# A change to a kernel

A Trainium2 kernel in raw Bass. Each change is traced through the code before it is run; then its result is given, and at the end why.

## The inputs

From the reference program:

~~~python
kernel_name = 'mk_xattn_ffn_d2_seqx_r8_758b27'
~~~

The reference program's inputs, by name, type and shape:

~~~text
x: float32 [32, 64, 512]
ctx_4096: float32 [32, 64, 512]
L0_ffn_lora_A: float32 [8, 16, 512]
L0_ffn_lora_B: float32 [8, 512, 16]
L0_ffn_W: float32 [512, 512]
L0_ffn_bias: float32 [512]
L0_ffn_lora_weights: float32 [8]
L1_xattn_Wq: float32 [512, 512]
L1_xattn_bq: float32 [512]
L1_xattn_Wk: float32 [512, 128]
L1_xattn_bk: float32 [128]
L1_xattn_Wv: float32 [512, 128]
L1_xattn_bv: float32 [128]
L1_xattn_Wo: float32 [512, 512]
L1_xattn_bo: float32 [512]
L1_ffn_gate_w: float32 [512, 8]
L1_ffn_up_w: float32 [512, 1024]
L1_ffn_down_w: float32 [1024, 512]
L1_ffn_fc1_w: float32 [512, 256]
L1_ffn_fc2_w: float32 [256, 512]
L1_ffn_expert_w: float32 [256, 256]
L1_ffn_ln_gamma: float32 [512]
L1_ffn_ln_beta: float32 [512]
~~~

## The kernel

This version passes the check below. Parts that the changes do not touch are left out, as marked.

~~~python
from contextlib import ExitStack
import concourse.bass as bass
import numpy as np
from concourse import mybir
ALU = mybir.AluOpType
ACT = mybir.ActivationFunctionType
AX = mybir.AxisListType
F32 = mybir.dt.float32
F32R = mybir.dt.float32r
BF16 = mybir.dt.bfloat16
P = 128
BATCHES, SEQ, D = 32, 64, 512
TOKENS = BATCHES * SEQ
NT = TOKENS // P
DC = D // P
TOP = 8
ADAPT, RANK = 8, 16
LORA_SCALE = 32 / RANK
NKV, GROUPS, HD = 8, 4, 16
KVW = NKV * HD
PAIRS = NKV // 2
PART = NKV // 2
INNER, LAT, EXPERTS = 1024, 256, 8
IC = INNER // P
EPS = 1e-5
PIECE = 1024
WARM = 5
HALF = D // 2
# ... lines 29 to 33 left out
SMALL = SEL0 + PAIRS * P
STACK = 2 * HD
GUARD = 3 * STACK
def transform(n, inputs, swapped):
    h = n // 2
    m = np.zeros((inputs, n))
    s = np.arange(inputs)
    for f in range(h + 1):
        m[:, f] = np.cos(2 * np.pi * ((f * s) % n) / n)
    for f in range(1, h):
        m[:, h + f] = -np.sin(2 * np.pi * ((f * s) % n) / n)
    return np.roll(m, h, axis=1) if swapped else m
def inverse(n, outputs, swapped, sign=0):
    h = n // 2
    m = np.zeros((n, outputs))
    s = np.arange(outputs)
    for f in range(h + 1):
        weight = (1.0 if f in (0, h) else 2.0) / n
        angle = 2 * np.pi * ((f * s) % n) / n
        if not swapped:
# ... lines 54 to 56 left out
        elif 0 < f < h:
            m[f], m[h + f] = sign * weight * np.sin(angle), -sign * weight * np.sin(angle)
    return m
def constants():
    dft = np.zeros((P, DFT))
    ends = lambda m: np.concatenate([m[:SEQ - 1], m[SEQ - 1:].sum(0, keepdims=True)])
    small = np.zeros((P, SMALL))
    for b in range(2):
        rows = slice(SEQ * b, SEQ * b + SEQ)
        plain = transform(SEQ, SEQ, False)
        dft[rows, Q0:Q0 + P] = np.concatenate([plain, plain], axis=1)
        dft[rows, K0:K0 + P] = np.concatenate([plain, transform(SEQ, SEQ, True)], axis=1)
        dft[rows, V0:V0 + P] = ends(transform(2 * SEQ, 2 * SEQ - 1, False))
        dft[rows, W0:W0 + P] = transform(2 * SEQ, SEQ, False)
# ... lines 71 to 74 left out
    small[:, HEAD0:HEAD0 + PART] = np.tile(np.repeat(np.eye(PART), HD, axis=0), (2, 1))
# ... lines 76 to 79 left out
    small[:, PAIR0:PAIR0 + 2] = np.tile(np.repeat(np.eye(2), HD, axis=0), (PAIRS, 1))
    small[:, HALF0], small[:, EPS0], small[:, MINUS0] = -0.5, EPS, -1.0
    return dft.astype(np.float32), small.astype(np.float32)
def wait(eng, sem, value):
    if not (isinstance(value, int) and value <= 0):
        eng.wait_ge(sem, value)
def build(nc, x, ctx_in, ctx_tr, lora_a, lora_bt, w0_t, b0, lora_w, wq, bq, wk, bk, wv, bv, wo, bo,
# ... lines 87 to 91 left out
    x2_rows = nc.dram_tensor("x2_rows", [TOKENS, D], F32, kind="Internal").ap()
    with ExitStack() as ctx:
        def sb(name, shape, dt=F32, stack=ctx):
            return stack.enter_context(nc.sbuf_tensor(name, shape, dt))
        def sem(name):
            return ctx.enter_context(nc.semaphore(name))
        ps_a = ctx.enter_context(nc.psum_tensor("ps_a", [P, 1024], F32))
        ps_b = ctx.enter_context(nc.psum_tensor("ps_b", [P, 1024], F32))
        singles = [ctx.enter_context(nc.psum_tensor(f"bank{i}", [P, 512], F32)) for i in (4, 5)]
        wide = ctx.enter_context(nc.psum_tensor("wide", [P, 1024], F32))
        bank = [ps_a[:, 0:512], ps_a[:, 512:1024], ps_b[:, 0:512], ps_b[:, 512:1024],
                singles[0][:], singles[1][:], wide[:, 0:512], wide[:, 512:1024]]
# ... lines 104 to 113 left out
        beta_all = sb("beta_all", [P, D])
        wq_h, wq_l = sb("wq_h", [P, DC * D], F32R), sb("wq_l", [P, DC * D], F32R)
        wkv_h, wkv_l = sb("wkv_h", [P, DC * 2 * KVW], F32R), sb("wkv_l", [P, DC * 2 * KVW], F32R)
        wo_h, wo_l = sb("wo_h", [P, DC * D], F32R), sb("wo_l", [P, DC * D], F32R)
# ... lines 118 to 188 left out
        SEMS = """stage2_in stage2_hi stage2_lo vbd_zero
# ... lines 190 to 203 left out
        S = {name: sem(name) for name in SEMS}
        x2_stored = (S["x2_stored"], S["x2_odd_stored"])
        block = ctx.enter_context(nc.Block())
        def cols(w, c, n):
            return w[:, c * n:(c + 1) * n]
        def rows(dram, t):
            return dram[bass.ts(t, P), :]
        LEAD = 3
        def pass1_loop(body, peeled=lambda i: None):
            for i in range(-LEAD, NT + 2):
                body(i)
                peeled(i)
        LORA_BANK, MERGE_BANK = (6, 7, 5, 6), (4, 3, 4, 3)
        def live(t):
            return not isinstance(t, int) or 0 <= t < NT
        LEAD2 = 4
        EARLY = NT - 2
        def early(i, later=0):
            return isinstance(i, int) and i == EARLY + later
        def turned_bank(t):
            return bank[4 if isinstance(t, int) and t == 0 else 5]
        def opening(i):
            return isinstance(i, int) and i == 1 - LEAD2
        def down_staged(i):
            return isinstance(i, int) and i < 3 - LEAD2
        def capped(n, t):
            return n * (min(max(t, 0), NT) if isinstance(t, int) else t)
        def pass2_loop(eng, body, peeled=lambda i: None):
            for i in range(1 - LEAD2, 2):
                body(i)
                peeled(i)
            with eng.Fori(2, NT - LEAD2) as i:
                body(i)
            for i in range(NT - LEAD2, NT + 1):
                body(i)
        wo_v = wo.rearrange("h d g n -> (h d) g n")
# ... lines 240 to 245 left out
        PIECES = []
        for n in range(2):
            PIECES.append(([(two[n], wq_v[:, 2 * n:2 * n + 2, :])], wq_h, wq_l, n))
        PIECES.append(([(four[0][:, :, 0:KVW], wk_v), (four[0][:, :, KVW:2 * KVW], wv_v)], wkv_h, wkv_l, 0))
        for n in range(2):
# ... lines 251 to 253 left out
        FIRST_UP = 5
        stage_in = (S["stage_in"], S["stage_odd_in"])
        LANDED = [16 * sum(len(PIECES[m][0]) for m in range(n % 2, n + 1, 2)) for n in range(len(PIECES))]
        def piece_of(i):
            return i - 1 if 0 <= i - 1 < len(PIECES) else None
        @block.sync
        def _(sp):
# ... lines 261 to 269 left out
            def load2(t):
                if live(t):
                    if isinstance(t, int) and t < 2:
                        sp.wait_ge(x2_stored[t], 16)
                        sp.wait_ge(S["xn1_s"], NT)
                        sp.wait_ge(S["v_ps"], NT)
                    wait(sp, S["qx_ps"], t)
                    sp.dma_start(xn3[:], rows(x2_rows, t)).then_inc(S["tile_loaded"], 16)
                    wait(sp, S["ct_lo"], t)
                    sp.dma_start(ctx2[:], rows(turned_rows, t)).then_inc(S["ctx2_loaded"], 16)
# ... lines 280 to 308 left out
            def peeled(i):
                if i == -3:
                    sp.dma_start(gate_raw[:], gate_w.rearrange("(c p) n -> p c n", p=P)).then_inc(S["gate_in"], 16)
                    for tile, dram in ((b0_all[:], b0), (bq_all[:], bq), (bkv_all[:, 0:KVW], bk),
                                       (bkv_all[:, KVW:2 * KVW], bv), (bo_all[:], bo), (gamma_all[:], gamma),
                                       (beta_all[:], beta)):
                        sp.dma_start(tile, dram.rearrange("(a n) -> a n", a=1).to_broadcast([P, tile.shape[1]])
                                     ).then_inc(S["bcast_in"], 16)
            pass1_loop(body, peeled)
            def body2(i):
                if not isinstance(i, int) or i + 4 >= 2:
                    load2(i + 4)
                t = i + 2
                if live(t):
                    wait(sp, S["x3_s"], t)
                    if isinstance(t, int) and t == 0:
                        sp.wait_ge(S["sel_s"], 3)
                    sp.dma_start(x2_res[:], rows(x2_rows, t)).then_inc(S["res2_loaded"], 16)
                t = i - 1
                if live(t):
                    sp.wait_ge(S["o_s"], t + 1)
                    sp.dma_start(rows(out_rows, t), z[:]).then_inc(S["out_stored"], 16)
            def peeled2(i):
                if i == 1 - LEAD2:
                    for stored in x2_stored:
                        sp.wait_ge(stored, 8 * NT)
                    sp.wait_ge(S["stage_lo"], len(PIECES))
                    sp.dma_start(x2_res[GUARD:, :], small_in[GUARD:, SEL0:SMALL]).then_inc(S["sel_in"], 16)
                if down_staged(i):
                    c = i + LEAD2 - 1
                    wait(sp, S["stage2_lo"], c)
                    sp.dma_start(stage2[:].rearrange("p (c n) -> p c n", c=DC), down_v[:, DC * c:DC * (c + 1), :]
                                 ).then_inc(S["stage2_in"], 16)
            pass2_loop(sp, body2, peeled2)
            sp.wait_ge(S["out_stored"], 16 * NT)
        @block.scalar
        def _(act):
            def stack(out, halves, parts):
                for part in parts:
                    for p in range(PAIRS):
                        last = act.activation(out[STACK * part:STACK * (part + 1), p, :],
                                              halves[STACK * p:STACK * (p + 1), :].bitcast(F32), ACT.Copy)
                return last
            def context_high(t):
                if live(t):
                    act.wait_ge(S["ctx2_loaded"], 16 * (t + 1))
                    wait(act, S["kv_ps"], t)
                    act.activation(ct_h[:], ctx2[:], ACT.Copy).then_inc(S["ct_hi"], 1)
            def query_high(t):
                if live(t):
                    act.wait_ge(S["qx_ps"], t + 1)
                    wait(act, S["qy_ps"], t)
                    act.activation(xt_h[:], turned_bank(t), ACT.Copy).then_inc(S["qx_hi"], 1)
            def body(i):
# ... lines 363 to 377 left out
                n = piece_of(i)
                if n is not None:
                    hi, part = PIECES[n][1], PIECES[n][3]
                    act.wait_ge(stage_in[n % 2], LANDED[n])
                    if n == FIRST_UP:
                        act.wait_ge(S["w0_add"], DC)
                        act.wait_ge(S["gate_split"], 2)
                    act.activation(cols(hi, part, PIECE), stage[n % 2][:], ACT.Copy).then_inc(S["stage_hi"], 1)
                if early(i):
                    context_high(0)
# ... lines 388 to 422 left out
            def peeled(i):
                if i == -1:
                    act.wait_ge(S["gate_in"], 16)
                    act.activation(rt_h[:, :, D:], gate_raw[:], ACT.Copy).then_inc(S["gate_split"], 1)
            pass1_loop(body, peeled)
            for c in range(2):
                act.wait_ge(S["ef_ps"], c + 1)
                act.activation(ex_fc2[:, c, :], bank[(3, 1)[c]], ACT.Copy).then_inc(S["ef_ready"], 1)
            act.wait_ge(S["x2_s"], NT)
            def body2(i):
                t = i + 1
# ... lines 434 to 458 left out
                if live(t):
                    if isinstance(t, int) and t == 0:
                        for stored in x2_stored:
                            act.wait_ge(stored, 8 * NT)
                    wait(act, S["kbd_s"], 3 * t)
                    act.wait_ge(S["kt_hi"], t + 1)
# ... lines 465 to 481 left out
                if live(t):
                    if isinstance(t, int) and t == 0:
                        act.wait_ge(S["stage2_lo"], 2)
                    wait(act, S["ht_ps"], 2 * t)
# ... lines 486 to 526 left out
        def _(pool):
            def rstd(t, mv, var, rs, n):
                pool.wait_ge(S[f"mv{n}_s"], t + 1)
                pool.tensor_tensor(var[:], mv[:, 1:2], eps, ALU.add).then_inc(S[f"va{n}_s"], 1)
                pool.wait_ge(S[f"va{n}_s"], t + 1)
                pool.tensor_tensor(rs[:], var[:], half, ALU.pow).then_inc(S[f"rs{n}_s"], 1)
            def normaliser(t, mv, var, rs, nm, nb, n):
                rstd(t, mv, var, rs, n)
                pool.tensor_tensor(nm[:], mv[:, 0:1], minus, ALU.mult).then_inc(S[f"nm{n}_s"], 1)
                pool.wait_ge(S[f"rs{n}_s"], t + 1)
                pool.wait_ge(S[f"nm{n}_s"], t + 1)
                pool.tensor_tensor(nb[:], nm[:], rs[:], ALU.mult).then_inc(S[f"nb{n}_s"], 1)
            pool.wait_ge(S["const_in"], 16)
            def body(i):
# ... lines 541 to 550 left out
                n = piece_of(i)
                if n is not None:
                    hi, lo, part = PIECES[n][1:]
                    pool.wait_ge(S["stage_hi"], n + 1)
                    pool.tensor_tensor(cols(lo, part, PIECE), stage[n % 2][:], cols(hi, part, PIECE).bitcast(F32), ALU.subtract
                                       ).then_inc(S["stage_lo"], 1)
                if early(i):
# ... lines 558 to 575 left out
            pass1_loop(body)
            pool.wait_ge(S["x2_s"], NT)
            heads = head_of.unsqueeze(2).to_broadcast([P, PART, SEQ])
            def body2(i):
                t = i - 1
                if live(t):
                    pool.wait_ge(S["zn_s"], t + 1)
                    pool.tensor_tensor(z[:], z[:], gamma_all[:], ALU.mult).then_inc(S["zg_s"], 1)
                    pool.wait_ge(S["zg_s"], t + 1)
                    pool.wait_ge(S["x3c_s"], t + 1)
                    pool.tensor_tensor(z[:], z[:], x3c[:], ALU.add).then_inc(S["o_s"], 1)
                t = i + 3
                if live(t):
                    def spread(out, kt, b):
                        k = kt[:, SEQ * b:SEQ * (b + 1)].bitcast(F32).unsqueeze(1).to_broadcast([P, PART, SEQ])
                        pool.tensor_tensor(out[:, b, :].rearrange("p (h k) -> p h k", h=PART), k, heads, ALU.mult
                                           ).then_inc(S["kbd_s"], 1)
                    pool.wait_ge(S["kt_hi"], t + 1)
                    wait(pool, S["g_ps"], 2 * t)
                    spread(kbd_b, kt_h, 0)
                    spread(kbd_b, kt_h, 1)
                t = i + 2
                if live(t):
                    pool.wait_ge(S["y_hi"], t + 1)
                    wait(pool, S["wo_ps"], t)
                    pool.tensor_tensor(y_l[:], y_flat, y_h[:].bitcast(F32),
                                       ALU.subtract).then_inc(S["y_lo"], 1)
                    pool.wait_ge(S["res2_loaded"], 16 * (t + 1))
                    pool.tensor_tensor(x2_res[:], x2_res[:], bo_all[:], ALU.add).then_inc(S["x2b_s"], 1)
                t = i + 4
                if live(t):
                    rstd(t, mv3, va3, rs3, 3)
                t = i + 1
                if live(t):
                    pool.wait_ge(S["x3_s"], t + 1)
                    wait(pool, S["x3c_s"], t)
                    pool.tensor_tensor(x3b[:], x3[:], beta_all[:], ALU.add).then_inc(S["x3b_s"], 1)
                t = i + 3
                if live(t):
                    pool.wait_ge(S["kp_s"], t + 1)
                    wait(pool, S["s_ps"], 2 * t)
                    pool.tensor_tensor(k_stack[0:GUARD].rearrange("r p b (h k) -> r (p b) h k", h=2),
                                       k_pairs.rearrange("r p (b k) -> r (p b) k", b=2).unsqueeze(2)
                                       .to_broadcast([GUARD, 2 * PAIRS, 2, SEQ]),
                                       head_of_pair[0:GUARD].unsqueeze(1).unsqueeze(3)
                                       .to_broadcast([GUARD, 2 * PAIRS, 2, SEQ]), ALU.mult).then_inc(S["kbd_s"], 1)
                t = i + 2
                if live(t):
                    rstd(t, mv4, va4, rs4, 4)
                t = i + 1
                if live(t):
                    pool.wait_ge(S["relu_s"], 2 * t + 2)
                    pool.tensor_tensor(act2[:], act2[:], act2[:], ALU.mult).then_inc(S["h_s"], 1)
                t = i
                if live(t):
                    rstd(t, mv5, va5, rs5, 5)
            pass2_loop(pool, body2)
        def wait_alone(eng, sem, value, done, times):
            value = value if isinstance(value, int) else eng.snap(eng.to_reg(value))
            eng.wait_ge(done, times)
            wait(eng, sem, value)
        @block.vector
        def _(dve):
            dve.memset(blank[:], 0.0).then_inc(S["blank_s"], 1)
            def context_low(t):
                if live(t):
                    dve.wait_ge(S["ct_hi"], t + 1)
                    wait(dve, S["kv_ps"], t)
                    dve.tensor_tensor(ct_l[:], ctx2[:], ct_h[:].bitcast(F32), ALU.subtract
                                      ).then_inc(S["ct_lo"], 1)
                    dve.wait_ge(S["tile_loaded"], 16 * (t + 1))
                    dve.bn_stats(bn3[:], xn3[:]).then_inc(S["bn3_s"], 1)
                    wait_alone(dve, S["bn3_s"], t + 1, S["x_loaded"], 16)
                    dve.bn_aggr(mv3[:], bn3[:]).then_inc(S["mv3_s"], 1)
            def normalised(t):
                if live(t):
                    dve.wait_ge(S["rs3_s"], t + 1)
                    dve.tensor_scalar(xn3[:], xn3[:], mv3[:, 0:1], rs3[:], ALU.subtract, ALU.mult
                                      ).then_inc(S["xn3_s"], 1)
            def keys_values(t):
                if live(t):
                    dve.wait_ge(S["kv_ps"], t + 1)
                    wait(dve, S["qkt_ps"], t)
                    wait(dve, S["vbd_s"], t)
                    dve.tensor_tensor(kv_sb[:], bank[2][:, 0:2 * KVW], bkv_all[:], ALU.add).then_inc(S["kv_s"], 1)
                    dve.wait_ge(S["qx_hi"], t + 1)
                    wait(dve, S["qy_ps"], t)
                    dve.tensor_tensor(xt_l[:], turned_bank(t), xt_h[:].bitcast(F32), ALU.subtract
                                      ).then_inc(S["qx_lo"], 1)
            def queries(t):
                if live(t):
                    dve.wait_ge(S["qy_ps"], t + 1)
                    wait(dve, S["qkt_ps"], t)
                    dve.tensor_tensor(q_sb[:].rearrange("p (g h d) -> p h g d", g=GROUPS, h=NKV),
                                      bank[0].rearrange("p (h g d) -> p h g d", g=GROUPS, h=NKV),
                                      bq_all[:].rearrange("p (h g d) -> p h g d", g=GROUPS, h=NKV), ALU.add
                                      ).then_inc(S["q_s"], 1)
# ... lines 673 to 739 left out
            def peeled(i):
                if i == -2:
                    dve.wait_ge(S["w0_in"], 16)
                    for c in range(DC):
                        dve.wait_ge(S["w0_ps"], c + 1)
                        dve.tensor_tensor(cols(w0_m, c, D), bank[LORA_BANK[c]], w0_sum[:, c, :], ALU.add
                                          ).then_inc(S["w0_add"], 1)
                if i == -1:
                    dve.wait_ge(S["gate_split"], 1)
                    dve.tensor_tensor(rt_l[:, :, D:], gate_raw[:], rt_h[:, :, D:].bitcast(F32), ALU.subtract
                                      ).then_inc(S["gate_split"], 1)
            pass1_loop(body, peeled)
            dve.wait_ge(S["x2_s"], NT)
            dve.memset(vbd[:], 0.0).then_inc(S["vbd_zero"], 1)
            dve.memset(zero_col[:], 0.0).then_inc(S["vbd_zero"], 1)
            dve.wait_ge(S["vbd_zero"], 2)
            def merged(c):
                dve.wait_ge(S["rt_ps"], c + 1)
                dve.tensor_copy(rt_h[:, c, 0:D], bank[MERGE_BANK[c]]).then_inc(S["rt_hi"], 1)
                dve.wait_ge(S["rt_hi"], c + 1)
                dve.tensor_tensor(rt_l[:, c, 0:D], bank[MERGE_BANK[c]], rt_h[:, c, 0:D].bitcast(F32), ALU.subtract
                                  ).then_inc(S["rt_lo"], 1)
            merged(0)
            def maxima(t, b):
                dve.wait_ge(S["g_ps"], 2 * t + b + 1)
                for r in range(2):
                    dve.tensor_reduce(gmax[:, b, :, r, :],
                                      bank[r].rearrange("p (n h k) -> p n h k", n=2, h=PART), AX.X, ALU.max
                                      ).then_inc(S["gmax_s"], 1)
            def body2(i):
# ... lines 770 to 813 left out
                    dve.wait_ge(S["wo_ps"], t + 1)
                    dve.wait_ge(S["x2b_s"], t + 1)
                    wait(dve, S["x3b_s"], t)
                    dve.tensor_tensor(x3[:], bank[2], x2_res[:], ALU.add).then_inc(S["x3_s"], 1)
                    dve.wait_ge(S["x3_s"], t + 1)
                    dve.bn_stats(bn4[:], x3[:]).then_inc(S["bn4_s"], 1)
                    wait_alone(dve, S["bn4_s"], t + 1, S["x_loaded"], 16)
                    dve.bn_aggr(mv4[:], bn4[:]).then_inc(S["mv4_s"], 1)
                t = i + 3
                if live(t):
                    maxima(t, 1)
                t = i
                if live(t):
                    dve.wait_ge(S["ht_hi"], 2 * t + 2)
                    dve.wait_ge(S["dn_ps"], 2 * t + 1)
                    dve.tensor_tensor(ht_l[:], bank[5], ht_h[:].bitcast(F32), ALU.subtract).then_inc(S["ht_lo"], 1)
                t = i + 2
                if live(t):
                    dve.wait_ge(S["rs4_s"], t + 1)
                    wait(dve, S["t4_ps"], t)
                    dve.tensor_scalar(xn4[:], x3[:], mv4[:, 0:1], rs4[:], ALU.subtract, ALU.mult
                                      ).then_inc(S["xn4_s"], 1)
                t = i + 3
                if live(t):
                    wait(dve, S["pv_ps"], 2 * t)
                    dve.wait_ge(S["kv_s"], t + 1)
                    for b in range(2):
                        for h in range(2):
                            v = kv_sb[SEQ * b:SEQ * (b + 1), KVW:2 * KVW].rearrange("k (p h d) -> k p h d", p=PAIRS, h=2)
                            last = dve.tensor_copy(vbd[SEQ * h:SEQ * (h + 1), b, :, h, :], v[:, :, h, :])
                    last.then_inc(S["vbd_s"], 1)
                    if isinstance(t, int) and t == 0:
                        dve.wait_ge(S["sel_in"], 16)
                        for b in range(2):
                            dve.tensor_copy(k_stack[GUARD:, :, b, :], x2_res[GUARD:, :].rearrange("r (p n) -> r p n", p=PAIRS)
                                            ).then_inc(S["sel_s"], 1)
                        zeros = zero_col[GUARD:, :].unsqueeze(2).to_broadcast([P - GUARD, PAIRS, D])
                        dve.tensor_tensor(q_stack[GUARD:], zeros, zeros, ALU.mult).then_inc(S["sel_s"], 1)
                keys_values(i + 4)
                if opening(i):
                    merged(2)
                    merged(3)
                t = i
                if live(t):
                    dve.wait_ge(S["dn_ps"], 2 * t + 2)
                    dve.wait_ge(S["routed_s"], t + 1)
                    wait(dve, S["out_stored"], 16 * t)
                    dve.tensor_tensor(z[:], bank[3], routed[:], ALU.add).then_inc(S["z_s"], 1)
                    dve.wait_ge(S["z_s"], t + 1)
                    dve.bn_stats(bn5[:], z[:]).then_inc(S["bn5_s"], 1)
                    wait_alone(dve, S["bn5_s"], t + 1, S["x_loaded"], 16)
                    dve.bn_aggr(mv5[:], bn5[:]).then_inc(S["mv5_s"], 1)
                queries(i + 4)
                if down_staged(i):
                    c = i + LEAD2 - 1
                    part = slice(DC * D * c, DC * D * (c + 1))
                    dve.wait_ge(S["stage2_hi"], c + 1)
                    dve.tensor_tensor(down_l[:, part], stage2[:], down_h[:, part].bitcast(F32), ALU.subtract
                                      ).then_inc(S["stage2_lo"], 1)
                t = i
                if live(t):
                    dve.wait_ge(S["rs5_s"], t + 1)
                    dve.tensor_scalar(z[:], z[:], mv5[:, 0:1], rs5[:], ALU.subtract, ALU.mult).then_inc(S["zn_s"], 1)
            pass2_loop(dve, body2)
        @block.tensor
        def _(pe):
            def split_product(out_ps, w_hi, w_lo, m_hi, m_lo, start, stop):
                pe.matmul(out_ps, w_hi, m_hi, start=start, stop=False)
                pe.matmul(out_ps, w_hi, m_lo, start=False, stop=False)
                return pe.matmul(out_ps, w_lo, m_hi, start=False, stop=stop)
            pe.wait_ge(S["blank_s"], 1)
            for _ in range(WARM):
                pe.matmul(bank[7], blank[:, 0:P], blank[:, 0:512], start=True, stop=True)
            pe.wait_ge(S["const_in"], 16)
            pe.wait_ge(S["first_in"], 16)
            pe.wait_ge(S["dft_loaded"], 16)
            def keys_values(t):
                if live(t):
                    pe.wait_ge(S["ct_lo"], t + 1)
                    wait(pe, S["x3_s"], t - 1)
                    for c in range(DC):
                        last = split_product(bank[2][:, 0:2 * KVW], cols(ct_h, c, P), cols(ct_l, c, P),
                                             cols(wkv_h, c, 2 * KVW), cols(wkv_l, c, 2 * KVW), c == 0, c == DC - 1)
                    last.then_inc(S["kv_ps"], 1)
                    pe.wait_ge(S["xn3_s"], t + 1)
                    wait(pe, S["ht_lo"], 2 * (t - 3))
                    for c in range(DC):
                        last = pe.transpose(cols(turned_bank(t), c, P), cols(xn3, c, P), ident)
                    last.then_inc(S["qx_ps"], 1)
            def queries(t):
                if live(t):
                    pe.wait_ge(S["qx_lo"], t + 1)
                    wait(pe, S["gmax_s"], 4 * t)
                    for c in range(DC):
                        last = split_product(bank[0], cols(xt_h, c, P), cols(xt_l, c, P),
                                             cols(wq_h, c, D), cols(wq_l, c, D), c == 0, c == DC - 1)
                    last.then_inc(S["qy_ps"], 1)
            def transform(out_ps, col, src):
                for b in range(2):
                    k = slice(SEQ * b, SEQ * (b + 1))
                    last = pe.matmul(out_ps[:, D * b:D * (b + 1)], dft[k, col:col + P], src[k, :], start=True, stop=True)
                return last
            def body(i):
                t = i + 2
                if live(t):
                    pe.wait_ge(S["xn1_s"], t + 1)
                    wait(pe, S["prod2_s"], t - 1)
                    transform(ps_a, Q0, xn1).then_inc(S["q_ps"], 1)
                    pe.wait_ge(S["ctx_loaded"], 16 * (t + 1))
                    wait(pe, S["vsw_s"], t)
                    transform(ps_b, K0, ctx_t).then_inc(S["k_ps"], 1)
                t = i
                if live(t):
                    pe.wait_ge(S["prod2_s"], t + 1)
                    wait(pe, S["x1_s"], t)
                    if t == 0:
                        pe.wait_ge(S["w0_add"], DC)
                    for j in range(2):
                        for b in range(2):
                            last = pe.matmul(bank[6][SEQ * b:SEQ * (b + 1), :], iout[j], prod2[:, b, j, :],
                                             start=(j == 0), stop=(j == 1))
                    last.then_inc(S["o_ps"], 1)
                t = i + 2
                if live(t):
                    pe.wait_ge(S["prod_s"], t + 1)
                    wait(pe, S["shift_s"], t)
                    for c in range(DC):
                        for b in range(2):
                            k = slice(P * c + SEQ * b, P * c + SEQ * (b + 1))
                            last = pe.matmul(bank[4][:, k], prod[:, b, P * c:P * (c + 1)], icorr, start=True, stop=True)
                    last.then_inc(S["corr_ps"], 1)
                t = i + 1
                if live(t):
                    pe.wait_ge(S["wgt_s"], t + 1)
                    if t == 0:
                        pe.wait_ge(S["w0_add"], 3)
                    wait(pe, S["xt_s"], i)
                    for c in range(DC):
                        last = pe.transpose(cols(bank[5], c, P), wgt[:, 2 * c:2 * c + 2, :].rearrange("p b s -> p (b s)"),
                                            ident)
                    last.then_inc(S["wt_ps"], 1)
                t = i + 2
                if live(t):
                    transform(ps_b, V0, ctx_t).then_inc(S["v_ps"], 1)
                if early(i, 1):
                    queries(0)
                t = i + 1
                if live(t):
                    pe.wait_ge(S["wt_s"], t + 1)
                    wait(pe, S["qf_s"], min(t + 2, NT))
                    transform(ps_a, W0, wt).then_inc(S["wf_ps"], 1)
                t = i - 1
                if live(t):
                    pe.wait_ge(S["xt_s"], t + 1)
                    wait(pe, S["x2_raw"], t)
                    if t == 0:
                        pe.wait_ge(S["w0_add"], DC)
                    for c in range(DC):
                        last = pe.matmul(bank[7], cols(x1t, c, P), cols(w0_m, c, D), start=(c == 0), stop=(c == DC - 1))
                    last.then_inc(S["ffn_ps"], 1)
                if early(i):
                    keys_values(0)
                t = i
                if live(t):
                    pe.wait_ge(S["xn2_s"], t + 1)
                    wait(pe, S["wt_s"], min(t + 2, NT))
                    for c in range(DC):
                        last = pe.transpose(cols(bank[5], c, P), cols(xn2, c, P), ident)
                    last.then_inc(S["xt_ps"], 1)
            def peeled(i):
                if i == -2:
                    pe.wait_ge(S["bt_ready"], 1)
                    for c in range(DC):
                        if c == 3:
                            pe.wait_ge(S["w0_add"], 1)
                        pe.matmul(bank[LORA_BANK[c]], cols(a_raw, c, P), b_t[:], start=True, stop=True
                                  ).then_inc(S["w0_ps"], 1)
            pass1_loop(body, peeled)
            pe.wait_ge(S["merge_in"], 48)
            pe.wait_ge(S["prod2_s"], NT)
            for c in range(2):
                for m in range(2):
                    last = pe.matmul(bank[(3, 1)[c]], ex_t[:, m, P * c:P * (c + 1)], fc2_raw[:, m, :],
                                     start=(m == 0), stop=(m == 1))
                last.then_inc(S["ef_ps"], 1)
            def merge(c):
                for k in range(2):
                    last = pe.matmul(bank[MERGE_BANK[c]], fc1_t[:, k, P * c:P * (c + 1)], ex_fc2[:, k, :],
                                     start=(k == 0), stop=(k == 1))
                last.then_inc(S["rt_ps"], 1)
            pe.wait_ge(S["ef_ready"], 2)
            pe.wait_ge(S["qx_lo"], 1)
            merge(0)
            pe.wait_ge(S["x2_s"], NT)
            pe.wait_ge(S["stage_lo"], len(PIECES))
            def routed_part(t, lo, hi, out_ps):
                for c in range(DC):
                    last = split_product(out_ps[:, 0:hi - lo], cols(t4_h, c, P), cols(t4_l, c, P),
                                         rt_h[:, c, lo:hi], rt_l[:, c, lo:hi], c == 0, c == DC - 1)
                last.then_inc(S["rt_out_ps"], 1)
            def body2(i):
                t = i + 1
                if live(t):
                    pe.wait_ge(S["xn4_s"], t + 1)
                    wait(pe, S["routed_s"], t)
                    for c in range(DC):
                        last = pe.transpose(cols(bank[4], c, P), cols(xn4, c, P), ident)
                    last.then_inc(S["t4_ps"], 1)
                t = i + 3
                if live(t):
                    pe.wait_ge(S["q_s"], t + 1)
                    pe.wait_ge(S["kv_s"], t + 1)
                    wait(pe, S["ngm_s"], t)
                    for g in range(GROUPS):
                        pe.transpose(cols(bank[0], g, P), cols(q_sb, g, P), ident)
                    pe.transpose(bank[1][:, 0:P], kv_sb[:, 0:KVW], ident).then_inc(S["qkt_ps"], 1)
                t = i
                if live(t):
                    pe.wait_ge(S["h_s"], t + 1)
                    wait(pe, S["qx_lo"], capped(1, t + 4))
                    for c in range(DC):
                        last = pe.transpose(cols(bank[5], c, P), cols(act2, c, P), ident)
                    last.then_inc(S["ht_ps"], 1)
                t = i + 2
                if live(t):
                    pe.wait_ge(S["vbd_s"], t + 1)
                    wait(pe, S["kv_s"], capped(1, t + 2))
                    wait(pe, S["z_s"], t - 2)
                    if isinstance(t, int) and t == 0:
                        pe.wait_ge(S["rt_lo"], DC)
                    for b in range(2):
                        pe.wait_ge(S["probs_s"], 2 * t + b + 1)
                        for n in range(2):
                            for p in range(PAIRS):
                                lhs = ones_bd if n else vbd[:, b, p].rearrange("k h d -> k (h d)")
                                last = pe.matmul(bank[2 + b][32 * p:32 * (p + 1), 256 * n:256 * (n + 1)], lhs,
                                                 probs[:, b, p, :], start=True, stop=True)
                        last.then_inc(S["pv_ps"], 1)
                t = i + 1
                if live(t):
                    pe.wait_ge(S["t4_lo"], t + 1)
                    wait(pe, S["probs_s"], capped(2, t + 2))
                    for n in range(2):
                        for c in range(DC):
                            w = slice(INNER * c + D * n, INNER * c + D * (n + 1))
                            last = split_product(bank[6 + n], cols(t4_h, c, P), cols(t4_l, c, P),
                                                 up_h[:, w], up_l[:, w], c == 0, c == DC - 1)
                        last.then_inc(S["u_ps"], 1)
                    routed_part(t, HALF, D + EXPERTS, bank[4])
                def rough_scores(b):
                    for n in range(2):
                        for r in range(2):
                            k = slice(SEQ * r, SEQ * (r + 1))
                            last = pe.matmul(bank[r][:, HALF * n:HALF * (n + 1)],
                                             qt_b[k, b, 2 * n:2 * n + 2, :].rearrange("p g q -> p (g q)"), kbd_b[k, b, :],
                                             start=True, stop=True)
                    last.then_inc(S["g_ps"], 1)
                def down(t, part):
                    for c in range(DC):
                        last = split_product(bank[3], cols(ht_h, c, P), cols(ht_l, c, P),
                                             cols(down_h, DC * part + c, D), cols(down_l, DC * part + c, D),
                                             part == 0 and c == 0, part == 1 and c == DC - 1)
                    last.then_inc(S["dn_ps"], 1)
                t = i + 3
                if live(t):
                    pe.wait_ge(S["kbd_s"], 3 * t + 2)
                    pe.wait_ge(S["qt_bs"], t + 1)
                    pe.wait_ge(S["qt_lo"], t + 1)
                    pe.wait_ge(S["kt_lo"], t + 1)
                    rough_scores(0)
                if opening(i):
                    merge(1)
                t = i
                if live(t):
                    if isinstance(t, int) and t == 0:
                        pe.wait_ge(S["stage2_lo"], 2)
                    pe.wait_ge(S["ht_lo"], 2 * t + 1)
                    wait(pe, S["y_s"], capped(2, t + 3))
                    down(t, 0)
                t = i + 2
                if live(t):
                    pe.wait_ge(S["y_lo"], t + 1)
                    for g in range(GROUPS):
                        last = split_product(bank[2], cols(y_h, g, P), cols(y_l, g, P),
                                             cols(wo_h, g, D), cols(wo_l, g, D), g == 0, g == GROUPS - 1)
                    last.then_inc(S["wo_ps"], 1)
                t = i
                if live(t):
                    for c in range(DC):
                        last = pe.transpose(cols(bank[5], c, P), cols(act2, DC + c, P), ident)
                    last.then_inc(S["ht_ps"], 1)
                t = i + 3
                if live(t):
                    pe.wait_ge(S["gmax_s"], 4 * t + 2)
                    rough_scores(1)
                t = i + 1
                if live(t):
                    wait(pe, S["x3_s"], capped(1, t + 2))
                    routed_part(t, 0, HALF, bank[2][:, HALF:])
                keys_values(i + 4)
                t = i + 3
                if live(t):
                    pe.wait_ge(S["gmax_s"], 4 * t + 4)
                    turned = bank[1][0:NKV].rearrange("h (g b q) -> h b g q", g=GROUPS, b=2)
                    for b in range(2):
                        for n in range(2):
                            last = pe.transpose(turned[:, b, 2 * n:2 * n + 2, :],
                                                gmax[:, b, n].rearrange("p r h -> p (r h)"), ident)
                    last.then_inc(S["gmt_ps"], 1)
                if opening(i):
                    for c in (2, 3):
                        pe.wait_ge(S["rt_lo"], c - 1)
                        merge(c)
                t = i
                if live(t):
                    pe.wait_ge(S["ht_lo"], 2 * t + 2)
                    down(t, 1)
                def scores(t, b):
                    for p in range(PAIRS):
                        last = pe.matmul(wide[:, 256 * p:256 * (p + 1)], k_stack[:, p, b, :],
                                         q_stack[:, p, :].rearrange("r (g b q) -> r g b q", g=GROUPS, b=2)[:, :, b, :],
                                         start=True, stop=True)
                    last.then_inc(S["s_ps"], 1)
                t = i + 3
                if live(t):
                    pe.wait_ge(S["kbd_s"], 3 * t + 3)
                    pe.wait_ge(S["sel_s"], 3)
                    pe.wait_ge(S["qs_s"], t + 1)
                    pe.wait_ge(S["ngm_s"], t + 1)
                    wait(pe, S["relu_s"], 2 * (t - 1))
                    scores(t, 0)
                queries(i + 4)
                t = i + 3
                if live(t):
                    pe.wait_ge(S["probs_s"], 2 * t + 1)
                    scores(t, 1)
            pass2_loop(pe, body2)
_INS = ["x", "ctx_4096", "ctx_turned", "L0_ffn_lora_A", "L0_ffn_lora_B", "L0_ffn_W", "L0_ffn_bias", "L0_ffn_lora_weights",
        "L1_xattn_Wq", "L1_xattn_bq", "L1_xattn_Wk", "L1_xattn_bk", "L1_xattn_Wv", "L1_xattn_bv",
        "L1_xattn_Wo", "L1_xattn_bo", "L1_ffn_gate_w", "L1_ffn_up_w", "L1_ffn_down_w", "L1_ffn_fc1_w",
        "L1_ffn_fc2_w", "L1_ffn_expert_w", "L1_ffn_ln_gamma", "L1_ffn_ln_beta"]
def kernel(**inputs):
    import numpy as _np
    import concourse.bacc as _bacc
    from concourse import mybir as _mybir
    from concourse.bass_utils import run_bass_kernel_spmd as _run
    nc = _bacc.Bacc("TRN2", target_bir_lowering=False, num_devices=1)
    arrays, args = {}, []
    dft, small = constants()
    laid = dict(inputs)
    laid["ctx_turned"] = _np.asarray(inputs["ctx_4096"]).reshape(NT, P, DC, P).transpose(0, 3, 2, 1)
    laid["L1_xattn_Wo"] = _np.asarray(inputs["L1_xattn_Wo"]).reshape(NKV, GROUPS, HD, D).transpose(0, 2, 1, 3)
    laid["L0_ffn_lora_A"] = _np.asarray(inputs["L0_ffn_lora_A"]).reshape(ADAPT * RANK, D)
    laid["L0_ffn_lora_B"] = _np.asarray(inputs["L0_ffn_lora_B"]).transpose(0, 2, 1).reshape(ADAPT * RANK, D)
    laid["L0_ffn_lora_weights"] = _np.repeat(_np.asarray(inputs["L0_ffn_lora_weights"]), RANK)[:, None]
    laid["L0_ffn_W"] = _np.asarray(inputs["L0_ffn_W"]).T
    laid["L1_ffn_fc1_w"] = _np.asarray(inputs["L1_ffn_fc1_w"]).T
    laid["L1_ffn_expert_w"] = _np.asarray(inputs["L1_ffn_expert_w"]).T
    named = [(name, _np.ascontiguousarray(laid[name])) for name in _INS] + [("dft", dft), ("small", small)]
    for name, a in named:
        arrays[f"in_{name}"] = a
        args.append(nc.dram_tensor(f"in_{name}", a.shape, _mybir.dt.from_np(a.dtype), kind="ExternalInput").ap())
    out = nc.dram_tensor("out", (BATCHES, SEQ, D), _mybir.dt.float32, kind="ExternalOutput").ap()
    build(nc, *args, out)
    return _run(nc, [arrays], core_ids=[0]).results[0]["out"]
~~~

## The check

Each version is built for the chip and then run in the instruction-level simulator with its race detector on. The run must end, and the outputs must be finite and agree with the reference within bounds. A version can fail by a data race, a semaphore race, a deadlock, NaN or inf, wrong values, a read of memory that it has not written, or a refusal by the build. The simulator fills memory that was never written with NaN and refuses most reads of bytes that still belong to an earlier tile.

## Change 1, to the kernel above

~~~diff
--- before.py
+++ after.py
@@ -1011,6 +1011,11 @@
                     last = split_product(out_ps[:, 0:hi - lo], cols(t4_h, c, P), cols(t4_l, c, P),
                                          rt_h[:, c, lo:hi], rt_l[:, c, lo:hi], c == 0, c == DC - 1)
                 last.then_inc(S["rt_out_ps"], 1)
+            def spin(n):
+                for _ in range(n):
+                    pe.matmul(bank[6], cols(wq_h, 0, P), cols(wq_h, 0, D), start=True, stop=True)
+            def turn(i):
+                return i if isinstance(i, int) else None
             def body2(i):
                 t = i + 1
                 if live(t):
@@ -1087,10 +1092,14 @@
                 if live(t):
                     if isinstance(t, int) and t == 0:
                         pe.wait_ge(S["stage2_lo"], 2)
+                    if turn(t) == NT - 1:
+                        spin(12)
                     pe.wait_ge(S["ht_lo"], 2 * t + 1)
                     wait(pe, S["y_s"], capped(2, t + 3))
                     down(t, 0)
                 t = i + 2
+                if turn(i) == -2:
+                    spin(26)
                 if live(t):
                     pe.wait_ge(S["y_lo"], t + 1)
                     for g in range(GROUPS):
@@ -1135,6 +1144,8 @@
                                          start=True, stop=True)
                     last.then_inc(S["s_ps"], 1)
                 t = i + 3
+                if turn(i) in (-3, -2):
+                    spin(8)
                 if live(t):
                     pe.wait_ge(S["kbd_s"], 3 * t + 3)
                     pe.wait_ge(S["sel_s"], 3)
~~~

### Trace

1. Hunks.
 - Hunk 1 adds `spin(n)`, which issues n matmuls into `bank[6]` (`wide[:, 0:512]`) from `wq_h` columns 0:128 and 0:512, with no wait and no increment. It also adds `turn(i)`, an integer filter.
 - Hunk 2 issues `spin(12)` at t = i = 15, before `down(15, 0)`.
 - Hunk 3 issues `spin(26)` at i = -2, before the `wo` product of t = 0.
 - Hunk 4 issues `spin(8)` at i = -3 and i = -2, before the waits for `scores(t, 0)`.

2. Operands. `wq_h` is `[P, DC * D]` = [128, 2048] F32R. The stationary slice is [128, 128], the moving slice [128, 512], and the output 512 fp32, exactly one 2 KiB bank. `queries` already uses F32R on both sides, with `wq_h` moving. Column slices 0:128 and 0:512 are in bounds, and both sides have K = 128.

3. Are the `wq_h` bytes written? Pieces 0 and 1 write them on ACT with `stage_hi`. Pool then subtracts and increments `stage_lo`, and PE runs `pe.wait_ge(S["stage_lo"], len(PIECES))` before `pass2_loop`. `queries` reads `wq_h` up to t = 15, issued at i = 11. No printed line writes it after pass 1.

4. Does the dynamic loop receive a spin? `pass2_loop` runs -3..1 as integers, Fori 2..11, then 12..16. In Fori, `turn` gives None; `None == NT - 1` and `None in (-3, -2)` are both false. No stray `t` arises: hunk 3 sits after `t = i + 2`, hunk 4 after `t = i + 3`, and neither assigns it.

5. First trip, i = -3. Could a pass 1 reader of bank 6 still be busy? Bank 6 held LoRA products 0 and 3, read by `w0_add`; PE waited for all DC of them. It then held the `o_ps` products. For t = 15, PE waits `xn2_s` at 16 before its transpose, and later `x2_s` at NT. The line reading bank 6 for x1 is left out, but x1 must exist before xn2, and `wait(pe, S["x1_s"], t)` shows that `x1_s` is the release of this bank. The chain through `xn2_s` covers the last tile. `merge` uses banks 4 and 3, and `ef` uses 3 and 1, so none touches 6. After `spin(8)`, `scores(0, 0)` writes `wide` with `start=True` and signals `s_ps`.

6. i = -2, hunk 3. Scores of t = 0 went into `wide` at i = -3 for b = 0 and 1, and ACT's exponentials read them. Would the spin erase scores not yet read? Earlier in the same trip the t = i + 2 = 0 section runs `pe.wait_ge(S["probs_s"], 2 * t + b + 1)` for b = 0, 1, hence `probs_s` at least 2. The ACT body is left out; the printed `scores(t, 1)` overwrites all of `wide` after `probs_s` 2t+1, so one increment stands for one whole read. Both reads are finished, and `spin(26)` starts behind them. The up product is first issued at i = -1, so no `relu` reader exists.

7. i = -2, hunk 4. Between the two spins, PE issues the `wo` product (bank 2), `rough_scores(1)` (banks 0, 1), `keys_values(2)` (banks 2 and 5) and the gmax transposes (bank 1). Nothing puts live data in bank 6. The spin precedes the wait on `relu_s`, whose value is `2 * (t - 1)` = 0 for t = 1 and is skipped anyway. Then `scores(1, 0)` overwrites the bank.

8. Last place, i = 15. Up products of t = 15 were written at i = 14 into banks 6 and 7; ACT reads them for `relu_s`. The spin stands before `ht_lo`, so which wait protects it? The same trip opens with `pe.wait_ge(S["h_s"], t + 1)` = 16; Pool raises `h_s` only after `pool.wait_ge(S["relu_s"], 2 * t + 2)` = 32. Both halves were read. Scores stopped at t = 15, i = 12. Middle trips, such as i = 6, are unchanged.

9. Accumulation bits. A start over bank 6 clears its bits; is a group open there? The up group closes at c = 3 and each score matmul starts and stops alone. `down(15, 0)` and `down(15, 1)` accumulate in bank 3, outside the cleared bank. The Trainium skill's PSUM page limits the clearing to the bank containing the output.

10. Neighbours on PE. A spin writes the same bank as the earlier or next PE write. The TensorE page states that matmuls start and complete in program order, and all of these use the full-row tile or follow in order, with score groups also at K = 128. Thus the `s_ps` increment comes after the spins. With no semaphore operation added, no count shifts and no wait cycle forms. Products of finite weights stay finite, and nothing reads them.

11. Weighing. No fault was found. The riskiest access is `spin(12)` over the up result of t = 15, closed by `pe.wait_ge(S["h_s"], t + 1)`; next is `spin(26)`, closed by the `probs_s` waits. The forecast is a pass, with the unseen ACT and DVE readers of `wide` as the remaining doubt.

Verdict before the run: it passes the check (chance of passing: 94 in 100).

### Result

The version passed the check. It also gave the right result on a Trainium2 chip.

## Why change 1 passed

A near version failed with a data race:

~~~text
PsumBankConflict: PSUM bank conflict (core 0): PE WRITE(wide) and the earlier Activation READ(wide) both use PSUM bank 6, partitions 0-31, and nothing orders them: the earlier instruction is Activation instruction #280 and engine PE is only synchronized with Activation instructions through #271.
Prior Instruction I-897 : ACT Activation wait:S[u_ps]>=1 out=[dt.float32@stage2_set:[[2048, 128], [1, 512]]] in=[dt.float32@wide_set:[[1024, 128], [1, 512]], 0, 1, 0] func=ActivationFunctionType.Relu  update:S[relu_s]++1
[cut]
~~~

From that version to this one:

~~~diff
--- before.py
+++ after.py
@@ -1145,5 +1145,5 @@
                     last.then_inc(S["s_ps"], 1)
                 t = i + 3
-                if turn(i) in (-3, -2, -1):
+                if turn(i) in (-3, -2):
                     spin(8)
                 if live(t):
~~~

The easiest break is a spin that writes `bank[6]` while ACT still reads `wide`. The near version also ran `spin(8)` at i = -1. In that trip t = i + 1 = 0 issues the first up product into `bank[6 + n]`, and ACT's Relu reads it after `S[u_ps]>=1`, which is the read in the message. The extra spin stood before `wait(pe, S["relu_s"], 2 * (t - 1))`, which is 2 for t = 2, so PE wrote bank 6 with nothing ordering it after that Relu. The message does not name the PE instruction; a spin matmul is the likely one.

With `(-3, -2)` no up product exists yet, because t = i + 1 is -2 or -1. At i = -2 the readers of the t = 0 scores are finished: `pe.wait_ge(S["probs_s"], 2 * t + b + 1)` reaches 2 earlier in that trip. At i = 15, `spin(12)` follows `pe.wait_ge(S["h_s"], t + 1)`. Pool raises `h_s` only after `relu_s` reaches 32.

The rule is that two engines' accesses to one PSUM bank and quadrant must be ordered. It comes from the message and from the Trainium skill's PSUM page, which counts a TensorE write against a ScalarE read as a collision.

The trace in hindsight. The forecast was right. Steps 6 to 8 decided it: `probs_s` covers the score reads, no up result exists before i = -1, and `h_s` covers the last Relu reads. Step 7 came close to the near version's fault: it noted that the spin precedes the `relu_s` wait and that the wait's value is 0 for t = 1. One trip later it is 2, which is where the near version failed. Step 5 rests on the left-out reader of bank 6 in pass 1, and step 6 on the left-out ACT reads behind `probs_s`. The simulator pass settles both doubts for the simulator. The right result on the chip agrees but does not prove the ordering.

To carry over. When filler matmuls are added to a software-pipelined PE stream, list for each trip which other engine may still read the target bank, and check that the wait releasing that read stands before the filler, not after it.
